# A change to a kernel

A Trainium2 kernel in raw Bass. Each change is traced through the code before it is run; then its result is given, and at the end why.

## The inputs

From the reference program:

~~~python
kernel_name = 'mk_cond_seq_d2_seqx_r8_4e81e3'
~~~

The reference program's inputs, by name, type and shape:

~~~text
x: float32 [2, 512, 144]
cond_1152: float32 [2, 144]
L0_cond_w_adaln: float32 [144, 864]
L0_cond_b_adaln: float32 [864]
L0_cond_w_qkv: float32 [144, 432]
L0_cond_b_qkv: float32 [432]
L0_cond_w_proj: float32 [144, 144]
L0_cond_b_proj: float32 [144]
L0_cond_w_gate: float32 [144, 4]
L0_cond_w1: float32 [4, 144, 576]
L0_cond_b1: float32 [4, 576]
L0_cond_w2: float32 [4, 576, 144]
L0_cond_b2: float32 [4, 144]
L1_cond_w_qkv: float32 [144, 432]
L1_cond_b_qkv: float32 [432]
L1_cond_w_proj: float32 [144, 144]
L1_cond_b_proj: float32 [144]
L1_cond_w_fc1: float32 [144, 576]
L1_cond_b_fc1: float32 [576]
L1_cond_w_fc2: float32 [576, 144]
L1_cond_b_fc2: float32 [144]
L1_cond_w_ada: float32 [144, 864]
L1_cond_b_ada: float32 [864]
~~~

## The kernel

This version passes the check below. Parts that the changes do not touch are left out, as marked.

~~~python
from contextlib import ExitStack
import concourse.bass as bass
from concourse import mybir
F32 = mybir.dt.float32
BF16 = mybir.dt.bfloat16
I32 = mybir.dt.int32
ALU = mybir.AluOpType
ACT = mybir.ActivationFunctionType
AX = mybir.AxisListType
P = 128
B, N, C = 2, 512, 144
NT = N // P
NH, HD = 16, 9
CR = C - P
E, HID = 4, 4 * C
CH = E * HID // P
E2 = E // 2
CHH = CH // 2
CH1 = -(-HID // P)
QKV = 3 + NT // 2
L = 2
EPS = 1e-6
SCALE = HD ** -0.5
PARTS = 3
PAIRS = PARTS * PARTS * HD
MROW = 96
MPARTS = 2
SROWS = MROW + MPARTS
G = 4
HG = NH // G
UNIT_LEAD = 6
OW = 32
STACK = {0: ((0, 2), (16, 1), (32, 0)), 1: ((49, 1), (65, 0)), 2: ((82, 0),)}
BIAS_ROWS = (48, 81, 98)
ROWS = 99
MASK1, MASK2 = 49, 82
WCOLS = {}
_at = 0
for _name, _n in (("qkv0", 3 * C), ("proj0", C), ("gate", E), ("w1", E * HID),
                  ("qkv1", 3 * C), ("proj1", C), ("fc1", HID)):
    WCOLS[_name] = (_at, _n)
    _at += _n
WN = _at
def schedule():
# ... lines 45 to 47 left out
    for l in range(L):
        n0 = B * l
        after = {(4, 3): [("osplit", l, 0)], (5, 0): [("turn", l, 0, "a")], (5, 2): [("proj", l, 0), ("ln", l, 2)],
                 (7, 0): [("turn", l, 0, "b")]}
# ... lines 52 to 63 left out
        if l == 0:
            s += [("tail", n0, 1), ("tail", n0, 2), ("osplit", l, 1), ("fc1", 0, 0, 0, CHH),
                  ("turn", l, 1, "a"), ("fc2", 0, 0, 0, 0, NT), ("proj", l, 1), ("ln", l, 3), ("fc2", 0, 0, 1, 0, NT),
                  ("fc1", 0, 1, 0, CHH), ("turn", l, 1, "b"), ("fc2", 0, 1, 0, 0, NT), ("gate", 1), ("fc2", 0, 1, 1, 0, NT),
                  ("ln", 1, 0), ("fc1", 1, 0, 0, CHH), ("turn", 1, 0, "a"), ("fc2", 1, 0, 0, 0, NT), ("qkv", 1, 0, 0, QKV),
                  ("fc2", 1, 0, 1, 0, NT)]
            s += [("fc1", 1, 1, 0, 5), ("max", B, 0), ("fc1", 1, 1, 5, 7), ("max", B, 1), ("fc1", 1, 1, 7, CHH)]
            for j in range(2 * NT):
                s += [("max", B, 2 + j // 2, j % 2 * NT // 2, (j % 2 + 1) * NT // 2),
# ... lines 73 to 75 left out
        else:
            s += [("tail", n0, 1), ("tail", n0, 2), ("osplit", l, 1), ("mlp1", 0, 0, 0, 1), ("turn", l, 1, "a"),
                  ("proj", l, 1), ("ln", l, 3), ("mlp1", 0, 0, 1, CH1), ("mlp2", 0), ("turn", l, 1, "b"), ("mlp1", 1, 0, 0, CH1), ("mlp2", 1)]
    return s
SCHED = schedule()
LATE0, LATE1 = 10, 6
PIECES = (((0, G), (G, NH)), tuple((h, h + G) for h in range(0, NH, G)))
PIECES_AT = (((0, 1), (0, 3), (1, 1), (1, 3)), ((2, 0), (2, 1), (2, 3), (3, 1)))
def pieces_after(stage):
    if stage[0] == "qkv" and stage[2] == 0 and stage[4] == QKV:
        return [(B * stage[1], piece) for piece in range(len(PIECES[0]))]
    if stage[0] == "slot" and stage[2:] in PIECES_AT[stage[1] // B]:
        return [(stage[1] + 1, PIECES_AT[stage[1] // B].index(stage[2:]))]
    return []
def unit_of(stage):
    u = stage[2] if stage[0] == "max" else NT * stage[2] + stage[3] + UNIT_LEAD if stage[0] == "slot" else None
    return u if u is not None and u < B * NH else None
def tiles_of(stage):
    return stage[3:5] if stage[0] == "max" and len(stage) > 3 else (0, NT)
def turns_pair(stage):
    if stage[0] not in ("max", "slot") or tiles_of(stage)[1] < NT:
        return None
    u = stage[2] if stage[0] == "max" else NT * stage[2] + stage[3] + UNIT_LEAD
    return (NH * stage[1] + u) // 2 - 1 if u % 2 == 0 and 2 <= u <= B * NH else None
def finishes(stage):
    if stage[0] == "slot" and stage[2]:
        return stage[2] - 1, stage[3]
    if stage[0] == "tail":
        return B * HG - 1, stage[2]
    return None, None
def banks_used(stage):
    kind, s, t = stage[0], 0, 0
    if kind == "ada":
        t = B if stage[1:] == (0, 0) else 1
    elif kind == "turn":
        t = 2
    elif kind == "qkv":
        t = stage[4] - stage[3]
    elif kind == "proj":
        s = NT // 2
    elif kind == "gate":
        s = 1
    elif kind in ("fc1", "mlp1"):
        t = stage[4] - stage[3]
    elif kind == "fc2":
        s = stage[5] - stage[4]
    elif kind == "mlp2":
        s = NT
    if kind == "slot":
# ... lines 125 to 133 left out
S_AT, T_AT = [0], [0]
for _stage in SCHED:
    _s, _t = banks_used(_stage)
    S_AT.append(S_AT[-1] + _s)
    T_AT.append(T_AT[-1] + _t)
WHERE = {}
for _i, _stage in enumerate(SCHED):
    WHERE[_stage] = _i
PAIR_STAGE = [i for i, stage in enumerate(SCHED) if turns_pair(stage) is not None]
def pair_turned(pair):
    return T_AT[PAIR_STAGE[pair] + 1]
def tile_used(i):
    _, l, b, buf = SCHED[i]
    if buf == "b":
        return max(j for j, s in enumerate(SCHED)
                   if j > i and (s[:2] == ("fc1" if l == 0 else "mlp1", b)))
    first = min(j for j, s in enumerate(SCHED) if j > i and s[0] in ("qkv", "proj"))
    return max(j for j, s in enumerate(SCHED) if s[:3] == SCHED[first][:3])
BACK_STAGE = [i for i, stage in enumerate(SCHED) if finishes(stage)[1] == 2]
def turned_back(gn):
    return S_AT[BACK_STAGE[gn] + 1]
def scores_ended(n):
    n0, b = n - n % B, n % B
    return T_AT[WHERE[("slot", n0, HG * (b + 1) - 1, NT - 1)]] + G
def hidden_parts(e):
    lo, parts = (e % E2) * HID, []
    while lo < (e % E2 + 1) * HID:
        hi = min((lo // P + 1) * P, (e % E2 + 1) * HID)
        parts.append((lo // P, lo % P, lo % P + hi - lo))
        lo = hi
    return parts
def added_before(i):
    same = [j for j in range(i) if SCHED[j][0] == "fc2" and SCHED[j][1] == SCHED[i][1] and
            SCHED[j][4] < SCHED[i][5] and SCHED[i][4] < SCHED[j][5]]
    return same[-1] + 1 if same else i
def turned_at(i):
    kind, b = SCHED[i][0], SCHED[i][2 if SCHED[i][0] in ("qkv", "proj") else 1]
    buf = "a" if kind in ("qkv", "proj") else "b"
    return T_AT[max(j for j in range(i) if SCHED[j][0] == "turn" and SCHED[j][2:] == (b, buf)) + 1]
def hidden_made(i, c):
    for j in range(i - 1, -1, -1):
        if SCHED[j][0] in ("fc1", "mlp1") and SCHED[j][3] <= c < SCHED[j][4]:
            return T_AT[j] + c - SCHED[j][3] + 1
def build(nc, t, out):
    ctx = ExitStack()
    with ctx:
        def sb(name, shape, dt=F32):
            return ctx.enter_context(nc.sbuf_tensor(name, shape, dt))
        def sem(name):
            return ctx.enter_context(nc.semaphore(name))
        banks = [ctx.enter_context(nc.psum_tensor(f"bank{i}", [P, 512], F32)) for i in range(8)]
        S_BANKS, T_BANKS, O_BANKS = banks[0:3], banks[3:6], banks[6:8]
        NS, NTB = len(S_BANKS), len(T_BANKS)
        qk_dram = nc.dram_tensor("qk_parts", (B * L, 2, PARTS, HD * NH, N), BF16, kind="Internal").ap()
        mod_dram = nc.dram_tensor("modulation", (L, 3, B, 2, C), F32, kind="Internal").ap()
# ... lines 189 to 193 left out
        before = sb("before", [P, E, E])
# ... lines 195 to 231 left out
        rec = sb("rec", [P, NT, G])
        big = sb("big", [P, CHH * N])
        hmid = big[:, :].rearrange("p (c n) -> p c n", n=N)
        wraw = big[0:ROWS, 0:WN]
        qkf, qkp = [], []
        for place in (prob, prob, prob, big):
            qkf.append(place[:, 0:3 * N].rearrange("p (c n) -> p c n", c=3))
            qkp.append(place[:, 3 * N:3 * N + 9 * N // 2].bitcast(BF16)
                       .rearrange("p (c i n) -> p c i n", c=3, i=PARTS))
        stats = sb("stats", [P, B, NT, 6])
# ... lines 242 to 261 left out
        ld_raw = [sem("ld_raw0"), sem("ld_raw1")]
        ld_w = [sem(f"ld_w{l}") for l in range(L)]
        c_ready = sem("c_ready")
        buf_ready = sem("buf_ready")
        v_ready = [sem(f"v_ready{b}") for b in range(B)]
        s_full, s_free = sem("s_full"), sem("s_free")
        t_full, t_free = sem("t_full"), sem("t_free")
        silu_exp = sem("silu_exp")
        silu_done = sem("silu_done")
        mod_out = sem("mod_out")
        mod_in = [[sem(f"mod_in{l}{part}") for part in range(3)] for l in range(L)]
        w_split = sem("w_split")
        w_ready = sem("w_ready")
        pool_step = sem("pool_step")
# ... lines 276 to 289 left out
        dve_step = sem("dve_step")
# ... lines 291 to 293 left out
        def _(sp):
            def row(v):
                return v.rearrange("(a n) -> a n", a=1)
# ... lines 297 to 307 left out
            late = [(mod_in[l][part], mod[l][:, :, 2 * part:2 * part + 2, :], mod_dram[l, part].partition_broadcast(P))
                    for l, part in ((0, 1), (0, 2))]
            late += [(ld_w[0], wproj[0][:, :], t["L0_cond_w_proj"][0:P]), (ld_w[0], wgate[:, :], t["L0_cond_w_gate"][0:P])]
            late += [(ld_w[0], w1[:, e * HID:(e + 1) * HID], t["L0_cond_w1"][e, 0:P, :]) for e in range(E)]
            for k in range(0, CH, CH // 3):
                late.append((ld_w[0], w2[:, k * C:(k + CH // 3) * C].rearrange("p (k c) -> p k c", c=C),
                             w2f[:, k:k + CH // 3, :]))
            late += [(ld_w[0], b2bc[:, :, :], t["L0_cond_b2"].partition_broadcast(P)),
                     (ld_w[1], wqkv[1][:, :], t["L1_cond_w_qkv"][0:P]),
                     (ld_w[1], wproj[1][:, :], t["L1_cond_w_proj"][0:P]),
                     (ld_w[1], wfc1[:, :], t["L1_cond_w_fc1"][0:P]),
                     (ld_w[1], wfc2[:, 0:full, :], t["L1_cond_w_fc2"][0:full * P].rearrange("(k p) c -> p k c", p=P)),
                     (ld_w[1], wfc2[0:HID - full * P, full, :], t["L1_cond_w_fc2"][full * P:HID]),
                     (ld_w[1], bfc2[:, :], t["L1_cond_b_fc2"].partition_broadcast(P))]
            late += [(mod_in[1][part], mod[1][:, :, 2 * part:2 * part + 2, :], mod_dram[1, part].partition_broadcast(P))
                     for part in range(3)]
            assert len(late) == LATE0 + LATE1 + 3 * L - 1
            for i, stage in enumerate(SCHED):
                if stage[0] == "qkv":
# ... lines 327 to 373 left out
        def _(pool):
            G_ = nc.gpsimd
            sources = {"qkv0": ("L0_cond_w_qkv", "L0_cond_b_qkv"), "proj0": ("L0_cond_w_proj", "L0_cond_b_proj"),
                       "gate": ("L0_cond_w_gate", None), "w1": ("L0_cond_w1", "L0_cond_b1"),
                       "qkv1": ("L1_cond_w_qkv", "L1_cond_b_qkv"), "proj1": ("L1_cond_w_proj", "L1_cond_b_proj"),
                       "fc1": ("L1_cond_w_fc1", "L1_cond_b_fc1")}
            def load_raw(name):
                done = ld_raw[name != "qkv0"]
# ... lines 382 to 397 left out
            def link(ins):
                step[0] += 1
                ins.then_inc(pool_step, 1)
                pool.wait_ge(pool_step, step[0])
            def split_weights(a, n):
                raw, stk = wraw[:, a:a + n], wstk[:, a:a + n]
                link(G_.tensor_copy(stk, raw))
                link(G_.tensor_scalar(stk, stk, mask1[0:ROWS, 0:1], 0.0, ALU.mult, ALU.add))
                link(G_.tensor_tensor(raw, raw, stk, ALU.add))
                link(G_.tensor_copy(stk, raw))
                link(G_.tensor_scalar(stk, stk, mask2[0:ROWS, 0:1], 0.0, ALU.mult, ALU.add))
                return G_.tensor_tensor(stk, raw, stk, ALU.add)
# ... lines 410 to 421 left out
                                 pattern=[[-1, P]], channel_multiplier=1)
            G_.affine_select(out=before[:, :, :], in_=before[:, :, :], compare_op=ALU.is_gt, fill=0.0, base=0,
                             pattern=[[1, E], [-1, E]], channel_multiplier=0).then_inc(c_ready, 1)
            pool.wait_ge(c_ready, 1)
            pool.wait_ge(ld_raw[0], 16 * 6)
            split_weights(*WCOLS["qkv0"]).then_inc(w_split, 1)
            pool.wait_ge(w_split, 1)
            pair_of_ones = 0x3F803F80
            for b in range(B):
                G_.memset(Qs[b][64:96, :, :].bitcast(I32), 0)
                link(G_.memset(Ks[b][64:96, :, :].bitcast(I32), 0))
                G_.memset(Ks[b][96:SROWS, :, :].bitcast(I32), pair_of_ones).then_inc(buf_ready, 1)
                pool.wait_ge(buf_ready, b + 1)
                if b == 0:
                    link(G_.memset(Va[1][:, :, :, :], 0.0))
                    G_.memset(Va[1][:, :, :, HD:HD + 1], 1.0).then_inc(v_ready[1], 1)
                    pool.wait_ge(v_ready[1], 1)
            for name in sources:
                if name != "qkv0":
                    load_raw(name)
            pool.wait_ge(ld_raw[1], 16 * (5 * 3 + 3 * E + 5 * 3))
            for k, (name, last) in enumerate((("proj0", "gate"), ("w1", "w1"), ("qkv1", "fc1"))):
                a = WCOLS[name][0]
                split_weights(a, sum(WCOLS[last]) - a).then_inc(w_split, 1)
        @block.vector
        def _(dve):
            V = nc.vector
            step = [0]
            def link(ins):
                step[0] += 1
                ins.then_inc(dve_step, 1)
                dve.wait_ge(dve_step, step[0])
            def take(at):
                dve.wait_ge(s_full, at + 1)
                return S_BANKS[at % NS]
            turn_stages = [i for i, stage in enumerate(SCHED) if stage[0] == "turn"]
            prepared = [0]
            def natural_free():
                if prepared[0]:
                    dve.wait_ge(t_full, T_AT[turn_stages[prepared[0] - 1] + 1])
                prepared[0] += 1
            def split_stack(src):
                col = {part: [r for rows in STACK.values() for r, q in rows if q == part] for part in range(PARTS)}
                at = {part: [stN[:, :, r:r + CR] for r in rows] for part, rows in col.items()}
                yield V.tensor_copy(at[0][0], src)
                V.tensor_copy(at[0][1], at[0][0]).then_inc(main_ready, 1)
                V.tensor_copy(at[0][2], at[0][0])
                yield V.tensor_tensor(rest[:, :, :], src, at[0][0], ALU.subtract)
                yield V.tensor_copy(at[1][0], rest[:, :, :])
                yield V.tensor_copy(at[1][1], at[1][0])
                V.tensor_tensor(at[2][0], rest[:, :, :], at[1][0], ALU.subtract).then_inc(nat_ready, 1)
            def heads_innermost(l):
                a = WCOLS[f"qkv{l}"][0]
                for src, dst in ((wqkv[l][:, :], wqk[l][:, :]), (wstk[:, a:a + 3 * C], wqk_stk[l][:, :])):
                    for w in range(2):
                        ins = V.tensor_copy(dst[:, w * P:(w + 1) * P].rearrange("p (d h) -> p d h", h=NH),
                                      src[:, w * C:(w + 1) * C].rearrange("p (h d) -> p d h", d=HD)[:, 0:HD - 1, :])
                    ins = V.tensor_copy(dst[:, 2 * P:2 * C], src[:, HD - 1:2 * C:HD])
                ins.then_inc(w_ready, 1)
            def norm(bs, l, b, shift, scale, amid=True):
                for c in range(B)[bs]:
                    for k in range(NT):
                        ins = V.bn_stats(stats[:, c, k, :], x[:, c, k, :])
                yield ins
                for c in range(B)[bs]:
                    for k in range(NT):
                        ins = V.bn_aggr(mv[:, c, k, :], stats[:, c, k, :])
                yield ins
                natural_free()
                def centre(tiles):
                    for k in tiles:
                        ins = V.scalar_tensor_tensor(hN[:, k, :], x[:, b, k, :], mv[:, b, k, 0:1],
                                                     mod[l][:, b, scale, :], ALU.subtract, ALU.mult)
                    return ins
                yield V.tensor_scalar(var[:, bs, :], mv[:, bs, :, 1], EPS, None, ALU.add)
                r, bits = rs[:, bs, :], rs[:, bs, :].bitcast(I32)
                yield V.tensor_single_scalar(bits, var[:, bs, :].bitcast(I32), 1, ALU.arith_shift_right)
                yield V.tensor_scalar(bits, bits, -1.0, float(0x5F3759DF), ALU.mult, ALU.add)
                for newton in range(3):
                    if amid:
                        centre([newton])
                    yield V.tensor_tensor(nw[:, bs, 0, :], r, r, ALU.mult)
                    if amid and newton == 1:
                        centre([3])
                    yield V.scalar_tensor_tensor(nw[:, bs, 1, :], nw[:, bs, 0, :], -0.5, var[:, bs, :],
                                                 ALU.mult, ALU.mult)
                    yield V.scalar_tensor_tensor(r, nw[:, bs, 1, :], 1.5, r, ALU.add, ALU.mult)
                if not amid:
                    dve.wait_ge(t_free, T_AT[WHERE[("ada", 0, 0)] + 1])
                    yield centre(range(NT))
                yield from norm_end(l, b, shift)
            def norm_end(l, b, shift):
                for k in range(NT):
                    ins = V.scalar_tensor_tensor(hN[:, k, :], hN[:, k, :], rs[:, b, k:k + 1], mod[l][:, b, shift, :],
                                                 ALU.mult, ALU.add)
                yield ins
                yield from split_stack(hN[:, :, P:C])
            def norm_again(l, b, shift, scale):
                natural_free()
                for k in range(NT):
                    ins = V.scalar_tensor_tensor(hN[:, k, :], x[:, b, k, :], mv[:, b, k, 0:1], mod[l][:, b, scale, :],
                                                 ALU.subtract, ALU.mult)
                yield ins
                yield from norm_end(l, b, shift)
            waiting = []
            def advance():
                while waiting:
                    gen, last = waiting[0]
                    if last is not None:
                        dve.wait_ge(dve_step, last)
                    ins = next(gen, None)
                    if ins is not None:
                        step[0] += 1
                        ins.then_inc(dve_step, 1)
                        waiting[0] = (gen, step[0])
                        return
                    waiting.pop(0)
            def finish():
                while waiting:
                    advance()
            def run(gen):
                finish()
                waiting.append((gen, None))
                finish()
            def split_max_first(pair, s_at):
                if pair >= 2:
                    dve.wait_ge(t_full, pair_turned(pair - 2))
                dve.wait_ge(s_free, s_at)
                V.tensor_copy(mpart[:, pair % 2, 0, :], nmax[:, pair % 2, :]).then_inc(m_first, 1)
            def split_max_second(pair):
                dve.wait_ge(m_first, pair + 1)
                V.tensor_tensor(mpart[:, pair % 2, 1, :], nmax[:, pair % 2, :], mpart[:, pair % 2, 0, :],
                                ALU.subtract).then_inc(m_split, 1)
            def gate_rows(l, b, gate, tiles):
                return mod[l][:, b, gate, :].unsqueeze(1).to_broadcast([P, tiles, C])
            def split_chunk(n, c, copied):
                rows = (P, P, 2 * NH)[c]
                f, q = qkf[n][0:rows, c, :], qkp[n]
                dve.wait_ge(t_free, copied)
                yield V.tensor_tensor(f, f, q[0:rows, c, 0, :], ALU.subtract)
                yield V.tensor_copy(q[0:rows, c, 1, :], f)
                V.tensor_tensor(q[0:rows, c, 2, :], f, q[0:rows, c, 1, :], ALU.subtract).then_inc(qk_split, 1)
            def add_experts(b):
                yield V.tensor_tensor(y[:, :, :], y[:, :, :], gate_rows(0, b, 5, NT), ALU.mult)
                yield V.tensor_tensor(x[:, b], x[:, b], y[:, :, :], ALU.add)
            def add_mlp(b):
                yield V.tensor_tensor(y[:, :, :], y[:, :, :], gate_rows(1, b, 5, NT), ALU.mult)
                V.tensor_tensor(x[:, b], x[:, b], y[:, :, :], ALU.add).then_inc(x_ready, 1)
            for r in BIAS_ROWS:
                V.memset(stN[:, :, r:r + 1], 1.0)
            V.memset(ones[:, :], 1.0)
            V.memset(siluBr[:, :, :], 1.0)
            link(V.memset(Va[0][:, :, :, :], 0.0))
            V.memset(Va[0][:, :, :, HD:HD + 1], 1.0).then_inc(v_ready[0], 1)
            for i, stage in enumerate(SCHED):
                kind, s_at = stage[0], S_AT[i]
                if kind == "ada":
                    if stage[1:] == (0, 0):
                        dve.wait_ge(silu_exp, 2)
                        V.tensor_scalar(ex[:, :], ex[:, :], 1.0, None, ALU.add)
                        link(V.tensor_scalar(exr[:, :], exr[:, :], 1.0, None, ALU.add))
                        V.reciprocal(ex[:, :], ex[:, :])
                        link(V.reciprocal(exr[:, :], exr[:, :]))
                        V.tensor_tensor(cT[:, :], cT[:, :], ex[:, :], ALU.mult)
                        link(V.tensor_tensor(cTr[:, :], cTr[:, :], exr[:, :], ALU.mult))
                        for b in range(B):
                            V.tensor_scalar(siluB[:, b, :], ones[:, :], cT[:, b:b + 1], None, ALU.mult)
                            ins = V.tensor_scalar(siluBr[0:CR, b, :], ones[0:CR, :], cTr[:, b:b + 1], None, ALU.mult)
                        ins.then_inc(silu_done, 1)
                elif kind == "ln":
                    _, l, which = stage
                    b = which % B
                    for part in range(3):
                        if l or which >= B and part:
                            dve.wait_ge(mod_in[l][part], 16)
                    at = 3 * (which // B)
                    if stage == ("ln", 0, 0):
                        for c in range(B):
                            dve.wait_ge(ld_x[c], 16)
                        waiting.append((norm(slice(0, B), l, b, at, at + 1, amid=False), None))
                    elif stage == ("ln", 0, 1):
                        waiting.append((norm_again(l, b, at, at + 1), None))
                    else:
                        waiting.append((norm(slice(b, b + 1), l, b, at, at + 1), None))
                elif kind == "turn":
                    finish()
                    if prepared[0] == 1:
                        dve.wait_ge(ld_qkv, 16)
                        dve.wait_ge(w_split, 1)
                        heads_innermost(0)
                elif kind == "qkv":
                    _, l, b, first, last = stage
                    n = B * l + b
                    chunks = [c for c in range(3) if first <= c < last]
                    if n == B * L - 1:
                        for c in chunks:
                            waiting.append((split_chunk(n, c, T_AT[i] + c - first + 1), None))
                        continue
                    finish()
                    steps = [split_chunk(n, c, T_AT[i] + c + 1) for c in chunks]
                    made = [0] * 3
                    for part in range(PARTS):
                        for c in chunks:
                            if part:
                                dve.wait_ge(dve_step, made[c])
                            ins = next(steps[c], None)
                            if ins is not None:
                                step[0] += 1
                                ins.then_inc(dve_step, 1)
                                made[c] = step[0]
                elif kind == "osplit":
                    _, l, b = stage
                    finish()
                    natural_free()
                    run(split_stack(oN[b][:, :, P:C]))
                elif kind == "proj":
                    _, l, b = stage
                    dve.wait_ge(mod_in[l][1], 16)
                    for k in range(NT // 2):
                        bank = take(s_at + k)
                        V.tensor_tensor(attn[:, 2 * k:2 * k + 2, :], bank[:, 0:2 * C].rearrange("p (t c) -> p t c", t=2),
                                        gate_rows(l, b, 2, 2), ALU.mult).then_inc(s_free, 1)
                    dve.wait_ge(s_free, s_at + NT // 2)
                    link(V.tensor_tensor(x[:, b], x[:, b], attn[:, :, :], ALU.add))
                elif kind == "gate":
                    b = stage[1]
                    bank = take(s_at)
                    V.tensor_copy(lg[:, :, :], bank[:, 0:NT * E].rearrange("p (t e) -> p t e", e=E)).then_inc(s_free, 1)
                    dve.wait_ge(s_free, s_at + 1)
                    me = lg[:, :, :].unsqueeze(3).to_broadcast([P, NT, E, E])
                    other = lg[:, :, :].unsqueeze(2).to_broadcast([P, NT, E, E])
                    V.tensor_tensor(cmp[:, 0], other, me, ALU.is_gt)
                    V.tensor_tensor(cmp[:, 1], other, me, ALU.is_equal)
                    link(V.tensor_reduce(gmax[:, :], lg[:, :, :], AX.X, ALU.max))
                    V.tensor_tensor(lg[:, :, :], lg[:, :, :], gmax[:, :].unsqueeze(2).to_broadcast([P, NT, E]),
                                    ALU.subtract).then_inc(logit_ready, 1)
                    early = before[:, :, :].unsqueeze(1).to_broadcast([P, NT, E, E])
                    link(V.tensor_tensor(cmp[:, 1], cmp[:, 1], early, ALU.mult))
                    link(V.tensor_tensor(cmp[:, 0], cmp[:, 0], cmp[:, 1], ALU.add))
                    link(V.tensor_reduce(rank[:, :, :], cmp[:, 0], AX.X, ALU.add))
                    dve.wait_ge(gate_exp, b + 1)
                    link(V.scalar_tensor_tensor(gex[:, :, :], rank[:, :, :], 2.0, gex[:, :, :], ALU.is_lt, ALU.mult))
                    link(V.tensor_reduce(gsum[:, :], gex[:, :, :], AX.X, ALU.add))
                    link(V.reciprocal(gsum[:, :], gsum[:, :]))
                    V.tensor_tensor(cw[b][:, :, :], gex[:, :, :], gsum[:, :].unsqueeze(2).to_broadcast([P, NT, E]),
                                    ALU.mult).then_inc(cw_ready, 1)
                elif stage == ("fc1", 0, 1, 0, CHH):
                    dve.wait_ge(ld_w[1], 16 * LATE1)
                    dve.wait_ge(w_split, 4)
                    heads_innermost(1)
                elif kind == "fc2":
                    _, b, half, e2, lo, hi = stage
                    if half == 0 and e2 == 0 and lo == 0:
                        dve.wait_ge(cw_ready, b + 1)
                        dve.wait_ge(ld_w[0], 16 * LATE0)
                        finish()
                        for e in range(E):
                            for k in range(NT):
                                if e == 0:
                                    ins = V.tensor_scalar(y[:, k, :], b2bc[:, 0, :], cw[b][:, k, 0:1], None, ALU.mult)
                                else:
                                    ins = V.scalar_tensor_tensor(y[:, k, :], b2bc[:, e, :], cw[b][:, k, e:e + 1],
                                                                 y[:, k, :], ALU.mult, ALU.add)
                            link(ins)
                    e = E2 * half + e2
                    dve.wait_ge(s_free, S_AT[added_before(i)])
                    for k in range(lo, hi):
                        bank = take(s_at + k - lo)
                        V.scalar_tensor_tensor(y[:, k, :], bank[:, 0:C], cw[b][:, k, e:e + 1], y[:, k, :],
                                               ALU.mult, ALU.add).then_inc(s_free, 1)
                        for _ in range(3):
                            advance()
                    dve.wait_ge(s_free, S_AT[i + 1])
                    if half and e2 and hi == NT:
                        waiting.append((add_experts(b), None))
                elif kind == "mlp2":
                    b = stage[1]
                    if b:
                        finish()
                        dve.wait_ge(x_ready, b)
                    for k in range(NT):
                        bank = take(s_at + k)
                        V.tensor_tensor(y[:, k, :], bank[:, 0:C], bfc2[:, :], ALU.add).then_inc(s_free, 1)
                        if b < B - 1:
                            for _ in range(4):
                                advance()
                        elif k % 2:
                            pair = slice(k - 1, k + 1)
                            dve.wait_ge(s_free, s_at + k + 1)
                            link(V.tensor_tensor(y[:, pair, :], y[:, pair, :], gate_rows(1, b, 5, 2), ALU.mult))
                            V.tensor_tensor(x[:, b, pair, :], x[:, b, pair, :], y[:, pair, :],
                                            ALU.add).then_inc(x_ready, 1)
                    if b < B - 1:
                        waiting.append((add_mlp(b), None))
                u = unit_of(stage)
                if u is not None:
                    pair, odd = (NH * stage[1] + u) // 2, u % 2
                    half = pair % 2
                    for k in range(*tiles_of(stage)):
                        bank = take(s_at + k - tiles_of(stage)[0])
                        V.tensor_reduce(nmax[:, half, odd * NT + k:odd * NT + k + 1], bank[:, :], AX.X, ALU.max,
                                        negate=True).then_inc(s_free, 1)
                        if k == 0 and not odd and u:
                            split_max_first(pair - 1, s_at)
                        elif k == 1 and not odd and u:
                            split_max_second(pair - 1)
                        else:
                            advance()
                            if stage[1] and u < B * NH // 2:
                                advance()
                if turns_pair(stage) is not None and u is None:
                    split_max_first(turns_pair(stage), s_at)
                    split_max_second(turns_pair(stage))
                g, k = finishes(stage)
                if k == 1 and kind == "tail":
                    gn = HG * stage[1] + g
                    dve.wait_ge(p_used, NT * (gn + 1))
                    dve.wait_ge(s_full, turned_back(gn - 2))
                    V.tensor_copy(oT[:, gn % 2, :], O_BANKS[gn % 2][:, :]).then_inc(o_copied, 1)
                if k == 2:
                    b, hg = g // HG, g % HG
                    at = S_AT[i + 1] - 1
                    o = take(at)[:, :].rearrange("p (t g w) -> p t g w", t=NT, g=G)
                    link(V.reciprocal(rec[:, :, :], o[:, :, :, HD]))
                    dst = oN[b][:, :, hg * G * HD:(hg + 1) * G * HD].rearrange("p t (g d) -> p t g d", d=HD)
                    V.tensor_tensor(dst, o[:, :, :, 0:HD], rec[:, :, :].unsqueeze(3).to_broadcast([P, NT, G, HD]),
                                    ALU.mult).then_inc(s_free, 1)
                    dve.wait_ge(s_free, at + 1)
        @block.scalar
        def _(act):
            A = nc.scalar
            last_use = {}
            def take(at):
                act.wait_ge(t_full, at + 1)
                return T_BANKS[at % NTB]
            act.dma_start(cT[:, :], t["cond_1152"][:, 0:P].rearrange("b c -> c b"),
                          allow_slow_non_contiguous=True).then_inc(ld_c, 16)
            act.dma_start(cTr[:, :], t["cond_1152"][:, P:C].rearrange("b c -> c b"),
                          allow_slow_non_contiguous=True).then_inc(ld_c, 16)
            for i, stage in enumerate(SCHED):
                kind, t_at = stage[0], T_AT[i]
                if kind == "ada":
                    _, l, part = stage
                    if stage[1:] == (0, 0):
                        act.wait_ge(ld_c, 32)
                        A.activation(ex[:, :], cT[:, :], ACT.Exp, scale=-1.0).then_inc(silu_exp, 1)
                        A.activation(exr[:, :], cTr[:, :], ACT.Exp, scale=-1.0).then_inc(silu_exp, 1)
                    for j in range(B if stage[1:] == (0, 0) else 1):
                        bank = take(t_at + j)
                        for r in range(2):
                            bias = 1.0 if 2 * part + r in (1, 4) else 0.0
                            cols = slice(r * C, (r + 1) * C)
                            if stage[1:] == (0, 0):
                                ins = A.activation(mod[0][:, j, r, :], bank[:, cols], ACT.Copy, bias=bias)
                            else:
                                ins = A.activation(mod_row[l, part][:, r, :], bank[0:B, cols], ACT.Copy, bias=bias)
                        ins.then_inc(t_free, 1)
                elif kind == "turn":
                    _, l, b, buf = stage
                    key = buf if buf == "a" else (buf, b)
                    if key in last_use:
                        j = last_use[key]
                        if SCHED[j][0] == "proj":
                            act.wait_ge(s_full, S_AT[j + 1])
                        else:
                            act.wait_ge(t_full, T_AT[j + 1])
                    last_use[key] = tile_used(i)
                    bank = take(t_at)
                    A.activation(hT[buf][b][:, :], bank[:, :], ACT.Copy).then_inc(t_free, 1)
                    bank = take(t_at + 1)
                    A.activation(hS[buf][b][:, :], bank[0:ROWS, 0:N // 2].bitcast(BF16), ACT.Copy).then_inc(t_free, 1)
                elif kind == "qkv":
                    _, l, b, first, last = stage
                    n = B * l + b
                    if n and first == 0:
                        act.wait_ge(qk_out[n - 1], 4 * 16)
                    if n == B:
                        act.wait_ge(p_used, NT * B * HG)
                    if n == B + 1 and first == 0:
                        act.wait_ge(s_full, S_AT[WHERE[("fc2", 1, 1, 1, NT - 1, NT)] + 1])
                    for c in range(first, last):
                        bank = take(t_at + c - first)
                        if c < 3:
                            rows = (P, P, 2 * NH)[c]
                            A.activation(qkf[n][0:rows, c, :], bank[0:rows, :], ACT.Copy)
                            A.activation(qkp[n][0:rows, c, 0, :], bank[0:rows, :], ACT.Copy).then_inc(t_free, 1)
                            continue
                        if c == 3 and n < B:
                            act.wait_ge(v_ready[n], 1)
                        elif c == 3:
                            act.wait_ge(p_used, NT * HG * (n - 1))
                        k = c - 3
                        A.activation(Va[b][:, 2 * k:2 * k + 2, :, 0:HD],
                                     bank[:, 0:2 * C].rearrange("p (t h d) -> p t h d", t=2, d=HD),
                                     ACT.Copy).then_inc(t_free, 1)
                elif kind == "gate":
                    b = stage[1]
                    act.wait_ge(logit_ready, b + 1)
                    if b:
                        act.wait_ge(cw_ready, b)
                    A.activation(gex[:, :, :], lg[:, :, :], ACT.Exp).then_inc(gate_exp, 1)
                elif kind in ("fc1", "mlp1"):
                    lo, hi = stage[3:5]
                    prev = [j for j in range(i) if SCHED[j][0] in ("fc2", "mlp2")]
                    if prev and lo == 0:
                        act.wait_ge(s_full, S_AT[prev[-1] + 1])
                    if stage[:2] == ("mlp1", 0) and lo == 0:
                        act.wait_ge(qk_out[B * L - 1], 4 * 16)
                    if kind == "fc1" and stage[1:] == (0, 0, 0, CHH):
                        act.wait_ge(w_split, 4)
                    for c in range(lo, hi):
                        rows = P if kind == "fc1" else min(P, HID - c * P)
                        bank = take(t_at + c - lo)
                        A.activation(hmid[0:rows, c, :], bank[0:rows, :], ACT.Gelu_apprx_tanh).then_inc(t_free, 1)
                if kind == "slot":
                    _, n0, g, k = stage
                    done = NT * (HG * n0 + g) + k
                    if g == 0 and k == 0:
                        act.wait_ge(qk_out[1 if n0 == 0 else B], 4 * 16)
                    for j in range(G):
                        bank = take(t_at + j)
                        if done >= 2 and j == 0:
                            act.wait_ge(p_used, done - 1)
                        A.activation(probs[:, k % 2, j, :], bank[:, :], ACT.Exp, scale=SCALE).then_inc(t_free, 1)
                pair = turns_pair(stage)
                if pair is not None:
                    if pair >= 2:
                        act.wait_ge(m_in[(pair - 2) % 4], 16 * ((pair - 2) // 4 + 1))
                    bank = take(T_AT[i + 1] - 1)
                    A.activation(mT[:, pair % 2, :], bank[0:MPARTS * 2 * NT, 0:P // 2].bitcast(BF16), ACT.Copy)\
                        .then_inc(t_free, 1)
                g, k = finishes(stage)
                if k == 1 and kind == "slot":
                    gn = HG * stage[1] + g
                    act.wait_ge(p_used, NT * (gn + 1))
                    if gn >= 2:
                        act.wait_ge(s_full, turned_back(gn - 2))
                    A.activation(oT[:, gn % 2, :], O_BANKS[gn % 2][:, :], ACT.Copy).then_inc(o_copied, 1)
            for n, (b, tiles) in enumerate(((0, slice(0, NT)), (1, slice(0, NT // 2)), (1, slice(NT // 2, NT)))):
# ... lines 861 to 865 left out
        def _(pe):
            M = nc.tensor
            turns = [0]
            from_attention = set()
            def fill_s(at):
                if at >= NS:
                    pe.wait_ge(s_free, at - NS + 1)
                return S_BANKS[at % NS]
            def fill_t(at):
                if at >= NTB:
                    pe.wait_ge(t_free, at - NTB + 1)
                return T_BANKS[at % NTB]
            def stacked(name, lo, hi):
                a, _ = WCOLS[name]
                return wstk[:, a + lo:a + hi]
            def second(n0, g, k):
                gn = HG * n0 + g
                b, h0 = g // HG, G * (g % HG)
                if k == 0 and gn >= 2:
                    pe.wait_ge(o_copied, gn - 1)
                pe.wait_ge(t_free, T_AT[WHERE[("slot", n0, g, k)]] + G)
                for j in range(G):
                    ins = M.matmul(O_BANKS[gn % 2][OW * j:OW * (j + 1), :], Va[b][:, k, h0 + j, :],
                                   probs[:, k % 2, j, :], start=(k == 0), stop=(k == NT - 1), skip_group_check=True)
                ins.then_inc(p_used, 1)
            for i, stage in enumerate(SCHED):
                kind, s_at, t_at = stage[0], S_AT[i], T_AT[i]
                if kind == "ada":
                    _, l, part = stage
# ... lines 895 to 900 left out
                    for j, (rows, main, others) in enumerate(outs):
                        bank = fill_t(t_at + j)
                        M.matmul(bank[0:rows, 0:2 * C], main, wada[l][:, cols], start=True, stop=False)
                        M.matmul(bank[0:rows, 0:2 * C], others, wadar[l][:, cols], start=False, stop=True)\
                            .then_inc(t_full, 1)
                elif kind == "turn":
                    _, l, b, buf = stage
                    turns[0] += 1
# ... lines 909 to 921 left out
                    ins.then_inc(t_full, 1)
                elif kind == "qkv":
                    _, l, b, first, last = stage
                    h, s = hT["a"][b], hS["a"][b]
                    turned = turned_at(i)
                    pe.wait_ge(t_free, turned - 1)
                    pe.wait_ge(w_ready, 1 + l)
                    pe.wait_ge(*((ld_qkv, 16) if l == 0 else (ld_w[1], 16 * LATE1)))
                    for c, lo, cols in ((0, 0, P), (1, P, P), (2, 2 * P, 2 * NH)):
                        if first <= c < last:
# ... lines 932 to 936 left out
                    for k2 in range(max(first - 3, 0), last - 3):
# ... lines 938 to 944 left out
                        ins.then_inc(t_full, 1)
                elif kind == "proj":
                    _, l, b = stage
                    h, s = hT["a"][b], hS["a"][b]
                    turned = turned_at(i)
                    pe.wait_ge(t_free, turned - 1)
                    pe.wait_ge(w_split, 2 if l == 0 else 4)
                    pe.wait_ge(ld_w[l], 16 * (LATE1 if l else LATE0))
                    for k2 in range(NT // 2):
                        bank = fill_s(s_at + k2)
# ... lines 955 to 961 left out
                        ins.then_inc(s_full, 1)
                elif kind == "gate":
                    b = stage[1]
                    h, s = hT["b"][b], hS["b"][b]
# ... lines 966 to 972 left out
                    ins.then_inc(s_full, 1)
                elif kind in ("fc1", "mlp1"):
                    b = stage[1]
                    h, s = hT["b"][b], hS["b"][b]
                    name, w, base = ("w1", w1, CHH * stage[2]) if kind == "fc1" else ("fc1", wfc1, 0)
                    first, last = stage[3:5]
                    pe.wait_ge(w_split, 3 if kind == "fc1" else 4)
                    turned = turned_at(i)
                    pe.wait_ge(t_free, turned - 1)
                    for c in range(first, last):
                        rows = P if kind == "fc1" else min(P, HID - c * P)
                        lo = (base + c) * P
                        bank = fill_t(t_at + c - first)
# ... lines 986 to 988 left out
                        M.matmul(bank[0:rows, :], stacked(name, lo, lo + rows), s[:, :], start=False, stop=True)\
                            .then_inc(t_full, 1)
                elif kind in ("fc2", "mlp2"):
                    b = stage[1]
                    first, last = stage[4:6] if kind == "fc2" else (0, NT)
                    for k in range(first, last):
# ... lines 995 to 999 left out
                            for c, lo, hi in parts:
                                if k == first:
                                    pe.wait_ge(t_free, hidden_made(i, c))
                                if kind == "fc2":
                                    chunk = CHH * stage[2] + c
                                    w = w2[lo:hi, chunk * C:(chunk + 1) * C]
                                else:
# ... lines 1007 to 1042 left out
                if k == 2:
                    gn = HG * stage[1] + g
                    pe.wait_ge(o_copied, gn + 1)
                    bank = fill_s(S_AT[i + 1] - 1)
                    for q in range(NT):
                        ins = M.transpose(bank[:, q * P:(q + 1) * P], oT[:, gn % 2, q * P:(q + 1) * P], ident[:, :])
                    ins.then_inc(s_full, 1)
def kernel(**inputs):
# ... lines 1051 to 1056 left out
    for name, value in inputs.items():
        a = _np.ascontiguousarray(value)
        arrays[f"in_{name}_dram"] = a
        args[name] = nc.dram_tensor(f"in_{name}_dram", a.shape, _mybir.dt.from_np(a.dtype),
                                    kind="ExternalInput").ap()
    out = nc.dram_tensor("out_0_dram", (B, N, C), F32, kind="ExternalOutput").ap()
# ... lines 1063 to 1066 left out
~~~

## The check

Each version is built for the chip and then run in the instruction-level simulator with its race detector on. The run must end, and the outputs must be finite and agree with the reference within bounds. A version can fail by a data race, a semaphore race, a deadlock, NaN or inf, wrong values, a read of memory that it has not written, or a refusal by the build. The simulator fills memory that was never written with NaN and refuses most reads of bytes that still belong to an earlier tile.

## Change 1, to the kernel above

~~~diff
--- before.py
+++ after.py
@@ -665,10 +665,12 @@
                     link(V.reciprocal(gsum[:, :], gsum[:, :]))
                     V.tensor_tensor(cw[b][:, :, :], gex[:, :, :], gsum[:, :].unsqueeze(2).to_broadcast([P, NT, E]),
                                     ALU.mult).then_inc(cw_ready, 1)
-                elif stage == ("fc1", 0, 1, 0, CHH):
-                    dve.wait_ge(ld_w[1], 16 * LATE1)
-                    dve.wait_ge(w_split, 4)
-                    heads_innermost(1)
+                elif kind in ("fc1", "mlp1"):
+                    finish()
+                    if stage == ("fc1", 0, 1, 0, CHH):
+                        dve.wait_ge(ld_w[1], 16 * LATE1)
+                        dve.wait_ge(w_split, 4)
+                        heads_innermost(1)
                 elif kind == "fc2":
                     _, b, half, e2, lo, hi = stage
                     if half == 0 and e2 == 0 and lo == 0:
~~~

### Trace

1. Hunk, only one: in the vector engine's stage chain, `elif stage == ("fc1", 0, 1, 0, CHH)` becomes `elif kind in ("fc1", "mlp1")`. It calls `finish()` on every such stage and keeps the `ld_w[1]`, `w_split` and `heads_innermost(1)` lines for the one stage. Touched: the list `waiting`, `dve_step`, and through pending generators hN, stN, rest, stats, mv, x, y, rs, nw, var, `nat_ready`, `main_ready`, `t_full`. No new buffer, shape or operand appears.

2. Does the wider `elif` steal a stage from a later branch? The arms after it are `fc2` and `mlp2`; neither matches fc1 or mlp1. After the chain, `unit_of` and `turns_pair` give None for these kinds, and `finishes` gives `None, None`. Nothing is lost.

3. What does `finish()` do? It loops `advance()`, which waits `dve_step` at `last`, issues the next piece and increments. Waits can arise inside a generator: `natural_free()` (t_full of the previous turn), `dve.wait_ge(t_free, copied)` in split_chunk and, in the norm of `ln 0,0` alone, a wait for `t_free` of ada(0,0). Could any of them point to a stage after the current one?

4. First trips, l = 0. Order printed: `osplit 0,1`, `fc1 0,0`, `turn 1 a`, `fc2`, `proj`, `ln 3`, `fc2 0,0,1`, `fc1 0,1`, `turn 1 b`. At fc1(0,0) the list is empty, because osplit ran `finish()` and `run(...)`, which finishes. At fc1(0,1) the ln 3 norm is pending; fc2(0,0,1) has done 4 × 3 = 12 advances. The norm yields stats, aggr, var, two bit steps and nine Newton steps (14), then one end step and three split steps: 18. So 6 remain, and `natural_free` was already passed at the third piece. Remaining pieces wait on `dve_step` only. The next stage, turn, called `finish()` anyway; the work now lands before `heads_innermost(1)` instead of after it.

5. Is that swap harmful? The norm tail writes hN, stN and rest; heads_innermost reads wqkv[1] and wstk and writes wqk[1], wqk_stk[1]. The last split_stack write is unlinked, but heads does not read stN. `w_ready` reaches 2 later in the stream, yet PE first needs it at qkv(1,0), several stages on. `ld_w[1]` and `w_split` do not depend on this drain: Pool's last splits run straight after its loads, though load_raw is partly left out.

6. Middle trip: fc1(1,0). Pending are add_experts(0), queued by fc2(0,1,1), and the norm of `ln 1,0`. add_experts: y times gate, wait, x plus y, wait; then the norm begins, reading x[:, 0] after that wait. `natural_free` waits t_full of turn(0,1,"b"), printed earlier than fc1(1,0). PE reaches it needing earlier `nat_ready` values and `t_free` from ACT; ACT's gelu in fc1(0,1) waits `s_full` of an earlier fc2. DVE has already issued its share of all those stages, so no cycle closes. The following `turn 1,0 a` would have drained the same list.

7. The pieces of fc1(1,1), 0–5, 5–7, 7–CHH, follow qkv(1,0), whose branch calls `finish()` and queues nothing for n = 2. The list is empty there, and the interleaved max stages queue nothing.

8. Last trips, l = 1. mlp1(0,0,0,1) follows osplit: empty. mlp1(0,0,1,CH1) follows `ln 3`: the whole norm runs now. Its `natural_free` waits turn(1,1,"a"), which precedes proj. Its x[:, 1] was linked by proj. Formerly mlp2(0) advanced it between y writes; y is not used by the norm. mlp1(1,...) follows turn b, whose `finish()` drained everything; add_mlp(0) was already queued and drained there. mlp2(1) still waits `x_ready`.

9. split_chunk for n = 3 waits t_free of its own qkv stage, which queued it, hence an earlier stage. Lines 73–75 of the schedule are left out; wherever it stands, the wait refers backward, and the printed ACT wait for qkv n = 3 is on an earlier fc2's `s_full`.

10. Could the earlier drain disturb semaphores? Generators stay in the same FIFO order on one engine, so `dve_step`, `nat_ready` and `main_ready` rise in the same order. Reuse of stN and hN before the transposes finish is closed by `natural_free` inside the generator itself.

11. Weighing: the change costs overlap only. The riskiest moved access is the norm of `ln 1,0` rewriting hN and stN during fc1(1,0); `dve.wait_ge(t_full, T_AT[turn_stages[prepared[0] - 1] + 1])` closes it, and it points backward. The forecast is a pass, with left-out schedule lines as the residual doubt.

Verdict before the run: it passes the check (chance of passing: 93 in 100).

### Result

The version failed with a data race.

~~~text
RaceCondition: Single-core race (core 0)
READ(y) without proper synchronization with prior op WRITE(y) which is DVE instruction #821, but this READ is only synchronized with DVE instructions through #820.
Prior Instruction I-1994 : DVE TensorTensor wait:S[s_full]>=316 out=[dt.float32@y_set+144:[[576, 128], [1, 144]]] in=[dt.float32@bank0_set:[[512, 128], [1, 144]], dt.float32@bfc2_set:[[144, 128], [1, 144]]] op=AluOpType.add  update:S[s_free]++1
Current Instruction I-1999 : DVE TensorTensor out=[dt.float32@y_set:[[576, 128], [1, 576]]] in=[dt.float32@y_set:[[576, 128], [1, 576]], dt.float32@mod1_set+720:[[1728, 128], [0, 4], [1, 144]]] op=AluOpType.mult  update:S[dve_step]++1
~~~

## Trying a fix

DVE write #821, I-1994, is the `mlp2` add into y+144, so k = 1, s_at = 314 and its wait is 316. I-1999 is `add_mlp(0)`'s multiply, reading all of y. #820 is k = 0: the k = 3 `take` needs PE to have counted that write in `s_free`, as three banks rotate. The later three writes have no such cover. `add_mlp` is queued with None. Before the change, 2 of the norm's 18 pieces outlived the 16 advances of `mlp2` (0), and their `dve_step` waits covered the y writes. The added `finish()` at `("mlp1", 0, 0, 1, CH1)` empties the list, so turn b starts `add_mlp` unguarded. The repair must wait for all four writes: `S_AT[i + 1]`, placed where `add_mlp` is queued. `fc2` and `mlp2` (1) already wait so.

~~~diff
--- before.py
+++ after.py
@@ -715,4 +715,5 @@
                                             ALU.add).then_inc(x_ready, 1)
                     if b < B - 1:
+                        dve.wait_ge(s_free, S_AT[i + 1])
                         waiting.append((add_mlp(b), None))
                 u = unit_of(stage)
~~~

Here `S_AT[i + 1]` is 318, and the four adds of `mlp2` (0) raise `s_free` from 314 to 318, so the wait covers every y write before the multiply. All four increments precede the wait on the same engine and need only matmuls already required by `take`, so no cycle arises. `mlp2` (1) still waits on `x_ready` before it reuses y. A second fault in the short remainder is the main doubt, and a small one. Chance of passing: 95 in 100.

The patched version passed the check.

The run confirms that the wait for `S_AT[i + 1]` removes the reported race, and that no second fault fails the check; the patched version was not run on a chip. It cures the fault and keeps the earlier drain. The wait comes just before turn b's `finish()`, so it gives up no printed work. "2 of the norm's 18 pieces" is false: `split_stack` yields four times, giving 19 pieces, and 3 outlived the 16 advances. That the tensor engine takes its banks for `mlp2` through `fill_s`, on which the cover of k = 0 rests, stands in left-out lines; the message's #820 agrees with it.

## Why change 1 failed

The deciding rule comes from the message and the Trainium skill's Vector engine page: issue order does not make a same-engine read-after-write safe. Before the change, the pieces of the norm issued after the last `y` write incremented `dve_step`, and `advance()` waited for them before popping the norm.

On a chip the outcome is unclear (not run): the page reports that one intervening Vector instruction removed staleness, and k = 1 has k = 2 and k = 3 behind it; k = 3 directly precedes the multiply, but its columns are read last.

The trace in hindsight. Step 8 went wrong. It noted "Formerly mlp2(0) advanced it between y writes; y is not used by the norm" and passed on, assuming that the norm mattered only through its data. It never asked which wait orders the first piece of `add_mlp`.

The printed code showed the gap: `advance()` skips its wait when `last` is None, and mlp2 with b = 0 has no closing wait. The fc2 branch has one, `dve.wait_ge(s_free, S_AT[i + 1])`, before it queues `add_experts`; the comparison was on the page, and the patched version adds the same line.

Step 10 treated unchanged FIFO order as enough, and step 11 repeated it with "costs overlap only". Step 4 miscounted the norm as 18 pieces; with 19, 7 remain after 12 advances, not 6. The miscount hid no fault, but the try took it over.

To carry over. When a change drains a queue of linked pieces earlier, check what the moved waits incidentally ordered: for each generator queued with no starting wait, find the wait that covers its first read once the queue ahead of it is empty.
